# A change to a kernel

A Trainium2 kernel in raw Bass. Each change is traced through the code before it is run; then its result is given, and at the end why.

## The inputs

From the reference program:

~~~python
kernel_name = 'mk_gps_d2_gnn_r8_ed2c9f'
~~~

The reference program's inputs, by name, type and shape:

~~~text
x: float32 [1250, 512]
src: int32 [40000]
dst: int32 [40000]
L0_gnn_gamma: float32 [3, 512]
L0_gnn_beta: float32 [3, 512]
L0_gnn_W: float32 [3, 512, 512]
L0_gnn_b: float32 [3, 512]
L0_mix_Wqkv: float32 [512, 1536]
L0_mix_Wout: float32 [512, 512]
L0_mix_bout: float32 [512]
L0_ffn_gate_w: float32 [16, 512]
L0_ffn_re_w1: float32 [16, 512, 256]
L0_ffn_re_b1: float32 [16, 256]
L0_ffn_re_w2: float32 [16, 256, 512]
L0_ffn_re_b2: float32 [16, 512]
L0_ffn_se_w1: float32 [2, 512, 256]
L0_ffn_se_b1: float32 [2, 256]
L0_ffn_se_w2: float32 [2, 256, 512]
L0_ffn_se_b2: float32 [2, 512]
L1_gnn_W1: float32 [512, 1024]
L1_gnn_a_src1: float32 [4, 256]
L1_gnn_a_dst1: float32 [4, 256]
L1_gnn_b1: float32 [1024]
L1_gnn_W2: float32 [1024, 1024]
L1_gnn_a_src2: float32 [4, 256]
L1_gnn_a_dst2: float32 [4, 256]
L1_gnn_b2: float32 [1024]
L1_gnn_Wfc: float32 [1024, 512]
L1_gnn_bfc: float32 [512]
L1_mix_Wqkv: float32 [1536, 512]
L1_mix_temperature: float32 [8, 1, 1]
L1_mix_Wproj: float32 [512, 512]
L1_mix_bproj: float32 [512]
L1_ffn_gate_w: float32 [512, 16]
L1_ffn_gate_b: float32 [16]
L1_ffn_shared_w1: float32 [512, 768]
L1_ffn_shared_b1: float32 [768]
L1_ffn_shared_w2: float32 [384, 512]
L1_ffn_shared_b2: float32 [512]
L1_ffn_shared_act: float32 [5]
L1_ffn_expert_w1: float32 [16, 512, 768]
L1_ffn_expert_b1: float32 [16, 768]
L1_ffn_expert_w2: float32 [16, 384, 512]
L1_ffn_expert_b2: float32 [16, 512]
L1_ffn_expert_act: float32 [16, 5]
~~~

## The kernel

This version passes the check below. Parts that the changes do not touch are left out, as marked.

~~~python
from contextlib import ExitStack
import concourse.bass as bass
import numpy as np
from concourse import mybir
from concourse.alu_op_type import AluOpType as ALU
ACT = mybir.ActivationFunctionType
AX_X = mybir.AxisListType.X
F32 = mybir.dt.float32
F16 = mybir.dt.float16
BF16 = mybir.dt.bfloat16
I32 = mybir.dt.int32
U16 = mybir.dt.uint16
P = 128
NODES = 1250
TS = 125
NT = NODES // TS
D = 512
KT = D // P
CHUNKS = [(0, 500), (500, 500), (1000, 250)]
PAIRS = KT
EDGES = 40000
EC = 125
# ... lines 23 to 30 left out
HEADS = 4
HC = 256
class Arena:
    def __init__(self, whole, start, end):
        self.whole, self.at, self.end = whole, start, end
    def take(self, words, parts=P):
        a = self.at
        self.at += words
        assert self.at <= self.end, (self.at, self.end)
        return self.whole[0:parts, a:a + words]
# ... lines 41 to 45 left out
    def sem(name):
        taken.append(nc.alloc_semaphore(name=f"{name}_{stage}"))
        return taken[-1]
# ... lines 49 to 55 left out
    return sem
def bcast_mid(ap, n):
    return ap.unsqueeze(1).to_broadcast([ap.shape[0], n, ap.shape[1]])
# ... lines 59 to 77 stand in the diff
            pool.memset(st.tri, 0.0).then_inc(zeroed, 1)
            pool.memset(st.before, 0.0).then_inc(zeroed, 1)
            pool.wait_ge(zeroed, 3)
            pool.affine_select(out=st.before, in_=st.before, compare_op=ALU.is_ge, fill=1.0,
                               base=0, pattern=[[-1, TS]], channel_multiplier=1)
            pool.affine_select(out=st.ident, in_=st.ident, compare_op=ALU.not_equal, fill=1.0,
                               base=0, pattern=[[-1, P]], channel_multiplier=1)
            tri = st.tri.rearrange("p (e j) -> p e j", j=16)
            pool.affine_select(out=tri, in_=tri, compare_op=ALU.is_ge, fill=1.0,
                               base=0, pattern=[[-1, 16], [1, 16]], channel_multiplier=0)
            pool.iota(st.iota16, pattern=[[1, NODES]], base=0, channel_multiplier=0,
# ... lines 89 to 95 stand in the diff
            dve.memset(st.blockmask[0:64, 0:64], 1.0)
            dve.memset(st.blockmask[0:64, 64:128], 0.0)
            dve.memset(st.blockmask[64:128, 0:64], 0.0)
            dve.memset(st.blockmask[64:128, 64:128], 1.0)
def stage_layernorm(nc, st, ar, kept=None):
# ... lines 101 to 106 left out
        sem = stage_semaphores(nc, ctx)
# ... lines 108 to 110 left out
        block = ctx.enter_context(nc.Block())
# ... lines 112 to 131 left out
        def _(pe):
            for t in range(NT):
                pe.wait_ge(normed_ready, t + 1)
                if t >= 4:
                    pe.wait_ge(placed, t - 3)
                for k in range(KT):
                    last = pe.transpose(st.bank[t % 4][:, k * TS:(k + 1) * TS],
                                        normed[:, t % NB, k * P:(k + 1) * P], st.ident[0:TS, 0:TS])
                last.then_inc(turned_ready, 1)
        @block.scalar
        def _(act):
            act.wait_ge(moments_ready, NT)
            act.activation(std, moments[:, :, 1], ACT.Sqrt, bias=st.eps[0:TS, :]).then_inc(std_ready, 1)
            for t in range(NT):
                act.wait_ge(turned_ready, t + 1)
                act.copy(st.turned[:, :, t * TS:(t + 1) * TS],
                         st.bank[t % 4][:, 0:KT * TS].rearrange("p (k n) -> p k n", k=KT)).then_inc(placed, 1)
def stage_mix(nc, st, ar, wqkv, wout, bout, temperature=None):
# ... lines 150 to 167 left out
    with ExitStack() as ctx:
        sem = stage_semaphores(nc, ctx)
# ... lines 170 to 174 left out
        low_ready, exp_ready = sem("low_ready"), sem("exp_ready")
# ... lines 176 to 180 left out
        block = ctx.enter_context(nc.Block())
# ... lines 182 to 185 left out
        def _(sp):
            if relu:
                for r in range(NR):
                    if r >= 2:
                        sp.wait_ge(raw_turned, r - 1)
                    rows = wq_rows[:, r, :] if r < 3 * KT else wo_rows[:, r - 3 * KT, :]
# ... lines 192 to 204 left out
        def _(pool):
            pool.wait_ge(b_loaded, 16)
            pool.tensor_tensor(st.res3, st.res3, bcast_mid(brow, NT), ALU.add).then_inc(res_biased, 1)
# ... lines 208 to 274 left out
        def _(act):
# ... lines 276 to 281 left out
            for n, (what, i) in enumerate(products):
# ... lines 283 to 291 left out
                elif not relu:
                    rows, cn = (P, CHUNKS[pc[i][1]][1]) if what == "q" else (TS, D)
# ... lines 294 to 306 left out
        def _(dve):
            dve.memset(vals[:, :, :, P:P + 1], 1.0).then_inc(ones_set, 1)
            lows = 0
            for n, (what, i) in enumerate(products):
# ... lines 311 to 315 left out
                if what == "k":
                    rows, cn, to, ready = TS, D, keys[:, i % 2, :], keys_ready
                else:
                    p, c = pc[i]
                    c0, cn = CHUNKS[c]
                    rows, to, ready = P, qt[:, p, c0:c0 + cn], q_ready
# ... lines 322 to 335 left out
                if what == "q" and i == 0:
                    dve.wait_ge(pair_used, NT)
                    if relu:
                        dve.wait_ge(t_loaded, 16)
                        two = temp8.rearrange("p (k h) -> p h k", h=2)
                        for half in range(2):
                            rows = slice(half * 64, half * 64 + 64)
                            dve.tensor_copy(temp[rows, :], two[rows, half, :]).then_inc(temp_ready, 1)
                        dve.wait_ge(temp_ready, 2)
                    for p in range(PAIRS):
                        at = (p % 2) * (P + 1)
# ... lines 347 to 376 left out
        block = ctx.enter_context(nc.Block())
        @block.sync
        def _(sp):
            sp.dma_start(out.rearrange("(t p) d -> p t d", p=TS), st.res3).then_inc(stored, 16)
            sp.wait_ge(stored, 16)
def load_bound(eng, cell, top):
    return eng.value_load(cell, min_val=0, max_val=top)
def stage_adjacency(nc, st, ar, src, dst):
# ... lines 385 to 399 left out
    zeros = ar.take(250, EC).bitcast(BF16)
    hot_src = ar.take(GROUP * NODES // 2, EC).bitcast(BF16).rearrange("p (u n) -> p u n", u=GROUP)
# ... lines 402 to 407 stand in the diff
        edges_loaded, nodes_ready, ends_ready = sem("edges_loaded"), sem("nodes_ready"), sem("ends_ready")
        edges_turned, least_ready, step, bound_ready = (
            sem("edges_turned"), sem("least_ready"), sem("step"), sem("bound_ready"))
        iota_ready, zeros_ready, hot_ready, hot_free = (
# ... lines 412 to 418 stand in the diff
            for e, edge in enumerate((src, dst)):
                sp.dma_start(raw[:, e, 0:FULL, :],
# ... lines 421 to 426 stand in the diff
                      allow_small_or_imprecise_dtypes=True).then_inc(iota_ready, 1)
            pool.iota(tile_lo, pattern=[[1, 1]], base=0, channel_multiplier=TS,
                      allow_small_or_imprecise_dtypes=True).then_inc(iota_ready, 1)
            pool.iota(tile_hi, pattern=[[1, 1]], base=TS, channel_multiplier=TS,
                      allow_small_or_imprecise_dtypes=True).then_inc(iota_ready, 1)
            for t in range(NT):
                pool.wait_ge(rows_copied, 3 * (t + 1))
                pool.tensor_scalar(st.absent[:, t, :], rows[:, t % 2, :], 0.0, ABSENT,
                                   ALU.is_equal, ALU.mult).then_inc(absent_set, 1)
                pool.wait_ge(absent_set, t + 1)
                diag = st.absent[:, t, t * TS:(t + 1) * TS]
                pool.affine_select(out=diag, in_=diag, compare_op=ALU.not_equal, fill=0.0,
                                   base=0, pattern=[[-1, TS]], channel_multiplier=1)
# ... lines 440 to 445 stand in the diff
            dve.wait_ge(nodes_ready, 2)
            for m, op in enumerate((ALU.min, ALU.max)):
# ... lines 448 to 581 left out
def stage_graph(nc, st, ar, gamma, beta, weights, bias):
# ... lines 583 to 590 left out
    std, scale, shift = ar.take(KT), ar.take(KT), ar.take(KT)
# ... lines 592 to 599 left out
    with ExitStack() as ctx:
        sem = stage_semaphores(nc, ctx)
        w_loaded, w_used, par_loaded = sem("w_loaded"), sem("w_used"), sem("par_loaded")
        step, deg_ready, root_ready, diag_ready, row_spread, row_ready = (
            sem("step"), sem("deg_ready"), sem("root_ready"), sem("diag_ready"), sem("row_spread"), sem("row_ready"))
# ... lines 605 to 610 left out
        block = ctx.enter_context(nc.Block())
        @block.sync
        def _(sp):
            for i, v in enumerate((gamma, beta, bias)):
                sp.dma_start(par_rows[i * LK:(i + 1) * LK, :],
                             v.rearrange("l (k p) -> (l k) p", p=P)).then_inc(par_loaded, 16)
            wv = weights.rearrange("l (k p) n -> l p k n", p=P)
            sp.dma_start(w, wv[0]).then_inc(w_loaded, 16)
            with sp.Fori(1, LAYERS) as i:
                sp.wait_ge(w_used, i)
                sp.dma_start(w, wv[bass.ds(i, 1)].rearrange("a p k n -> (a p) k n")).then_inc(w_loaded, 16)
# ... lines 622 to 720 left out
        def _(act):
# ... lines 722 to 725 left out
            act.wait_ge(row_ready, 4)
            with act.Fori(0, LAYERS) as i:
# ... lines 728 to 733 left out
                for s in range(NT):
                    act.wait_ge(x_turned, i * NT + s + 1)
                    act.activation(h[:, s, :], st.bank[s % 4][0:TS, :], ACT.Copy,
                                   scale=src_norm[:, s:s + 1]).then_inc(h_ready, 1)
# ... lines 738 to 744 left out
        block = ctx.enter_context(nc.Block())
        @block.vector
        def _(dve):
            for s in range(NT):
                part = st.counts[:, s, s * TS:(s + 1) * TS]
                dve.tensor_tensor(part, part, st.ident[0:TS, 0:TS], ALU.add).then_inc(looped, 1)
            dve.wait_ge(looped, NT)
            dve.tensor_copy(st.counts16, st.counts)
class L0_EXPERTS:
    top, shared, shared_weight, swiglu = 4, 2, 0.5, False
    slots = 384
    ff, blocks, w1_cols = 256, 2, 256
    gate_w, gate_b = "L0_ffn_gate_w", None
    w1, b1, w2, b2 = "L0_ffn_re_w1", "L0_ffn_re_b1", "L0_ffn_re_w2", "L0_ffn_re_b2"
    sw1, sb1, sw2, sb2 = "L0_ffn_se_w1", "L0_ffn_se_b1", "L0_ffn_se_w2", "L0_ffn_se_b2"
class L1_EXPERTS:
    top, shared, shared_weight, swiglu = 2, 1, 1.0, True
    slots = 256
    ff, blocks, w1_cols = 384, 3, 768
    gate_w, gate_b = "L1_ffn_gate_w", "L1_ffn_gate_b"
    w1, b1, w2, b2 = "L1_ffn_expert_w1", "L1_ffn_expert_b1", "L1_ffn_expert_w2", "L1_ffn_expert_b2"
    sw1, sb1, sw2, sb2 = "L1_ffn_shared_w1", "L1_ffn_shared_b1", "L1_ffn_shared_w2", "L1_ffn_shared_b2"
    act, sact = "L1_ffn_expert_act", "L1_ffn_shared_act"
def stage_experts(nc, st, ar, kind, ins, kept):
    rt_pairs = (routed_steps(kind.top, kind.slots) + 1) // 2
    total = NE + kind.shared
    rt = State()
    rt.most_pairs = rt_pairs
    rt.combine = ar.take(NT * total, TS)
    rt.bias1 = ar.take(total * kind.w1_cols // P)
    rt.act5 = ar.take(total * 5) if kind.swiglu else None
    rt.clamps = ar.take(total * 4) if kind.swiglu else None
    rt.place = ar.take(kind.top * NT, TS).bitcast(I32).rearrange("p (k t) -> p k t", k=kind.top)
    rt.weight = ar.take(kind.top * NT, TS).rearrange("p (k t) -> p k t", k=kind.top)
    rt.expert_of = ar.take(2 * rt_pairs, TS).bitcast(I32)
# ... lines 780 to 785 stand in the diff
def stage_gates(nc, st, ar, kind, ins, rt):
    total = NE + kind.shared
    combine, bias1, act5, clamps = rt.combine, rt.bias1, rt.act5, rt.clamps
    comb = combine.rearrange("p (t e) -> p t e", t=NT)
    gw_rows = ar.take(D, NE)
# ... lines 791 to 801 left out
    SLOTS, MAX_PAIRS = kind.slots, rt.most_pairs
# ... lines 803 to 816 left out
    exps = ar.take(total * 2).rearrange("p (e m) -> p e m", m=2) if kind.swiglu else None
    with ExitStack() as ctx:
        sem = stage_semaphores(nc, ctx)
        gw_loaded, b_loaded, act_loaded, gw_turned, gw_placed = (
            sem("gw_loaded"), sem("b_loaded"), sem("act_loaded"), sem("gw_turned"), sem("gw_placed"))
        b1_turned, logits_ready, step, exp_ready, comb_ready = (
            sem("b1_turned"), sem("logits_ready"), sem("step"), sem("exp_ready"), sem("comb_ready"))
# ... lines 824 to 829 stand in the diff
        @block.sync
        def _(sp):
            if kind.gate_b:
                sp.dma_start(gw, ins[kind.gate_w].rearrange("(k p) e -> p k e", p=P)).then_inc(gw_loaded, 16)
                sp.dma_start(gb, ins[kind.gate_b].unsqueeze(0).to_broadcast([TS, NE])).then_inc(gw_loaded, 16)
                sp.dma_start(act5[:, 0:NE * 5].rearrange("p (o x) -> p o x", o=1),
                             ins[kind.act].rearrange("e a -> (e a)").unsqueeze(0).unsqueeze(0)
                             .to_broadcast([P, 1, NE * 5])).then_inc(act_loaded, 16)
                sp.dma_start(act5[:, NE * 5:],
                             ins[kind.sact].unsqueeze(0).to_broadcast([P, 5])).then_inc(act_loaded, 16)
            else:
                sp.dma_start(gw_rows, ins[kind.gate_w]).then_inc(gw_loaded, 16)
            sp.dma_start(b1_rows[0:NE * per, :], ins[kind.b1].rearrange("e (f n) -> (e f) n", n=brow_w)).then_inc(b_loaded, 16)
            sb1 = ins[kind.sb1].rearrange("(f n) -> f n", n=brow_w) if kind.swiglu else ins[kind.sb1].rearrange("e (f n) -> (e f) n", n=brow_w)
            sp.dma_start(b1_rows[NE * per:NB, :], sb1).then_inc(b_loaded, 16)
# ... lines 845 to 850 stand in the diff
            for out, by in ((levels, SLOTS), (step_no, 1), (even, 2)):
                pool.iota(out, pattern=[[by, out.shape[1]]], base=0, channel_multiplier=0,
                          allow_small_or_imprecise_dtypes=True).then_inc(iotas_ready, 1)
            pool.wait_ge(slots_known, 1)
            pool.wait_ge(st.routed_zeroed, 16)
            for k in range(kind.top):
                for t in range(NT):
                    pool.indirect_dma_start(
                        out=st.routed, out_offset=bass.IndirectOffsetOnAxis(
                            ap=rt.place[:, k, t:t + 1].bitcast(mybir.dt.uint32), axis=0),
                        in_=rt.rows[:, t, :], in_offset=None).then_inc(rt.scattered, 16)
        @block.tensor
        def _(pe):
# ... lines 864 to 890 left out
            for t in range(NT):
                c, at = t // 4, (t % 4) * TS
# ... lines 893 to 901 left out
        def _(act):
            act.wait_ge(step, 2)
            act.activation(probs, probs, ACT.Exp).then_inc(exp_ready, 1)
            if not kind.swiglu:
                act.wait_ge(soft, 5)
                act.activation(logits, logits, ACT.Exp).then_inc(exp_ready, 1)
            if kind.swiglu:
                act.wait_ge(clamp_step, 1)
                act.activation(exps, exps, ACT.Exp).then_inc(clamp_step, 1)
                act.wait_ge(clamp_step, 2)
                act.activation(exps, exps, ACT.Ln, bias=st.ones[:, 0:1]).then_inc(clamp_step, 1)
        def find_places(dve):
            done = [0]
# ... lines 915 to 954 left out
        def _(dve):
# ... lines 956 to 987 left out
            dve.tensor_scalar(mask, rank, float(kind.top), None, ALU.is_lt).then_inc(mask_ready, 1)
            dve.tensor_scalar(picked, rank, float(kind.top), None, ALU.is_lt).then_inc(soft, 1)
# ... lines 990 to 993 left out
            else:
                dve.tensor_reduce(top1, probs, AX_X, ALU.max).then_inc(soft, 1)
                dve.wait_ge(soft, 3)
                dve.tensor_tensor(logits, probs, bcast_last(top1, NE), ALU.subtract).then_inc(soft, 2)
# ... lines 998 to 1030 left out
def stage_attention(nc, st, ar, ins):
    slots_w = ar.take(5 * NT * ONCOL, TS)
    st.slots = slots_w.rearrange("p (s t d) -> p s t d", s=5, t=NT)
    region = ar.take(2 * NT * (NODES // 2))
    rows = ar.take(4 * NODES)
    st.turned = rows.rearrange("p (k n) -> p k n", k=KT)
    spare = ar.take(NODES)
# ... lines 1038 to 1043 stand in the diff
        stage_scores(nc, st, rows, spare, diag, small)
        stage_attend(nc, st, region, rows, spare, diag, small)
    stage_linear(nc, st, region, ins["L1_gnn_Wfc"], ins["L1_gnn_bfc"])
def region_views(region):
    w = region[:, 0:8 * HEADS * HC]
    at = 8 * HEADS * HC
    a_rows = region[0:TS, at:at + 2 * HEADS * HC].rearrange("p (a h c) -> p a h c", a=2, h=HEADS)
# ... lines 1051 to 1056 left out
def stage_project(nc, st, region, spare, small, weight, a_src, a_dst, bias, layer):
# ... lines 1058 to 1061 left out
    score_src, score_dst = small[0], small[1]
    with ExitStack() as ctx:
        sem = stage_semaphores(nc, ctx)
# ... lines 1065 to 1067 left out
        block = ctx.enter_context(nc.Block())
        @block.sync
        def _(sp):
            sp.dma_start(w, weight.rearrange("(k p) n -> p k n", p=P)).then_inc(w_loaded, 16)
            for i, a in enumerate((a_src, a_dst)):
                sp.dma_start(a_rows[:, i].rearrange("p h c -> p (h c)"),
                             a.rearrange("h c -> (h c)").unsqueeze(0).to_broadcast([TS, HEADS * HC])).then_inc(a_loaded, 16)
            sp.dma_start(st.brow, bias.unsqueeze(0).to_broadcast([TS, HEADS * HC])).then_inc(bias_loaded, 16)
            sp.wait_ge(bias_loaded, 16)
        @block.gpsimd
        def _(pool):
            if layer == 0:
                pool.memset(st.slots[:, :, :, HC:ONCOL], 1.0).then_inc(ones_set, 1)
# ... lines 1081 to 1127 left out
        def _(dve):
            dve.wait_ge(a_loaded, 32)
            n = 0
            for t in range(NT):
                for head in range(HEADS):
                    dve.wait_ge(half_placed, 2 * t + head // 2 + 1)
                    for a, score in enumerate((score_src, score_dst)):
                        if n >= 2:
                            dve.wait_ge(scored, n - 1)
                        dve.tensor_tensor_reduce(out=junk[:, n % 2, :], in0=st.slots[:, head + 1, t, 0:HC],
# ... lines 1138 to 1151 stand in the diff
                if t >= 1:
                    dve.wait_ge(row_ready, t)
                dve.tensor_tensor(diag.rearrange("p (h n) -> p h n", h=HEADS), bcast_mid(st.ident[0:TS, 0:TS], HEADS),
# ... lines 1155 to 1177 stand in the diff
                pe.wait_ge(diag_ready, t + 1)
                if t >= 4:
                    pe.wait_ge(row_placed, t - 3)
                pe.matmul(st.bank[t % 4][0:TS, 0:HEADS * TS], st.ones[0:TS, 0:TS], diag,
                          start=True, stop=True).then_inc(row_ready, 1)
        @block.scalar
        def _(act):
            for t in range(NT):
                act.wait_ge(row_ready, t + 1)
                act.copy(src_rows[:, :, t * TS:(t + 1) * TS],
                         st.bank[t % 4][0:TS, 0:HEADS * TS].rearrange("p (h n) -> p h n", h=HEADS)).then_inc(row_placed, 1)
def stage_attend(nc, st, region, rows, spare, diag, small):
    score_src, score_dst, top, by_one, by_fifth, fifth_src = small
    HALF = NODES // 2
    HT = NT // 2
    prob = region[0:TS, :].rearrange("p (b s n) -> p b s n", b=2, s=NT)
# ... lines 1194 to 1207 stand in the diff
                u, s = n // NT, n % NT
                d0 = (u % 2) * HALF
                part = prob[:, u % 2, s, :]
                dve.wait_ge(exp_ready, n + 1)
                dve.tensor_tensor(part, part, st.counts16[:, s, d0:d0 + HALF], ALU.mult).then_inc(prob_ready, 1)
            def spread(head):
                for j in range(6):
# ... lines 1215 to 1217 left out
                    if n >= 1:
                        dve.wait_ge(row_ready, n)
                    dve.tensor_tensor(diag[:, 0:k * TS].rearrange("p (k n) -> p k n", k=k),
                                      bcast_mid(st.ident[0:TS, 0:TS], k),
                                      bcast_last((by_one, by_fifth)[r][:, 4 * c:4 * c + k, head], TS),
                                      ALU.mult).then_inc(diag_ready, 1)
            def outputs(u):
                head, half = u // 2, u % 2
                for j in range(HT):
# ... lines 1227 to 1232 left out
                    dve.wait_ge(recip_ready, n + 1)
                    dve.scalar_tensor_tensor(out=st.slots[:, head, t, 0:HC], in0=bank[0:TS, 0:HC],
# ... lines 1235 to 1252 stand in the diff
                    spread(head + 1)
            mask_with_counts(UNITS * NT - 1)
            outputs(UNITS - 1)
        @block.scalar
        def _(act):
            def place(head):
                for j in range(6):
                    r, c0, cn = j // 3, *CHUNKS[j % 3]
# ... lines 1261 to 1271 stand in the diff
            place(0)
            for u in range(UNITS):
                head, half = u // 2, u % 2
                d0 = half * HALF
                if half == 0:
                    act.wait_ge(row_placed, 6 * (head + 1))
                for s in range(NT):
# ... lines 1279 to 1281 left out
                    act.activation(arg[:, n % 2, :], row[:, head % 2, 1, d0:d0 + HALF], ACT.Identity,
                                   bias=fifth_src[:, s, head:head + 1]).then_inc(low_ready, 1)
# ... lines 1284 to 1289 left out
        def _(pe):
            def spread(head):
                for j in range(6):
                    cn = CHUNKS[j % 3][1]
                    n = head * 6 + j
                    pe.wait_ge(diag_ready, n + 1)
                    if n >= 2:
                        pe.wait_ge(row_placed, n - 1)
                    pe.matmul(st.bank[6 + n % 2][0:TS, 0:cn], st.ones[0:TS, 0:TS], diag[:, 0:cn],
                              start=True, stop=True).then_inc(row_ready, 1)
            spread(0)
            for u in range(UNITS):
                head, half = u // 2, u % 2
# ... lines 1303 to 1313 left out
def stage_linear(nc, st, region, weight, bias):
    w_flat, a_rows, gt = region_views(region)
    w = w_flat[:, 0:8 * D].rearrange("p (k n) -> p k n", k=8)
    with ExitStack() as ctx:
        sem = stage_semaphores(nc, ctx)
# ... lines 1319 to 1321 left out
        block = ctx.enter_context(nc.Block())
        @block.sync
        def _(sp):
            sp.dma_start(st.brow[:, 0:D], bias.unsqueeze(0).to_broadcast([TS, D])).then_inc(b_loaded, 16)
            sp.dma_start(w, weight.rearrange("(k p) n -> p k n", p=P)).then_inc(w_loaded, 16)
        @block.gpsimd
        def _(pool):
            pool.wait_ge(b_loaded, 16)
            pool.tensor_tensor(st.res3, st.res3, bcast_mid(st.brow[:, 0:D], NT), ALU.add).then_inc(res_biased, 1)
# ... lines 1331 to 1352 left out
        def _(act):
            for t in range(NT):
                for c in range(2):
                    act.wait_ge(tile_turned, 2 * t + c + 1)
                    if t >= 2:
                        act.wait_ge(y_ready, t - 1)
                    act.activation(gt[:, t % 2, 4 * c:4 * c + 4, :],
                                   st.bank[4 + 2 * (t % 2) + c][:, 0:4 * TS].rearrange("p (k n) -> p k n", k=4),
                                   ACT.Relu).then_inc(tile_placed, 1)
        @block.vector
        def _(dve):
            dve.wait_ge(res_biased, 1)
            for t in range(NT):
                dve.wait_ge(y_ready, t + 1)
                dve.tensor_tensor(st.res3[:, t, :], st.res3[:, t, :], st.bank[t % 2][0:TS, :],
                                  ALU.add).then_inc(y_added, 1)
# ... lines 1369 to 1376 stand in the diff
        gate = ar.take(2 * 500).rearrange("p (b n) -> p b n", b=2)
        up = ar.take(2 * 500).rearrange("p (b n) -> p b n", b=2)
# ... lines 1379 to 1382 left out
    STEPS = NC * F
    fc = [(c, f) for c in range(NC) for f in range(F)]
    HR = 0 if kind.swiglu else 1
# ... lines 1386 to 1393 stand in the diff
            sem("gate_low"), sem("gate_ready"), sem("sig_ready"), sem("up_low"), sem("up_done"), sem("mixed"))
# ... lines 1395 to 1412 stand in the diff
                    if kind.swiglu:
                        wv = w1[b].rearrange("p k (f x m) -> p k f m x", f=F, m=2)
# ... lines 1415 to 1418 left out
                    else:
                        for k in range(KT):
# ... lines 1421 to 1427 stand in the diff
                    for f in range(F):
                        last = pe.matmul(st.bank[6 + t % 2][0:TS, :], hid[b][:, f, t * TS:(t + 1) * TS],
                                         w2[b][:, f, :], start=(f == 0), stop=(f == F - 1))
# ... lines 1431 to 1438 left out
        def _(act):
            def expert(n, b, i):
# ... lines 1441 to 1445 left out
                act.copy(own[:, b, :], act5[:, (NE + n) * 5:(NE + n) * 5 + 1] if kind.swiglu else
                         bias1[:, (NE + n) * F:(NE + n) * F + F]).then_inc(own_set, 1)
                act.wait_ge(own_set, n + 1)
                for m, (c, f) in enumerate(fc):
                    c0, cn = CHUNKS[c]
                    if kind.swiglu:
                        act.wait_ge(gate_ready, n * STEPS + (m + 1))
                        act.wait_ge(mixed, n * STEPS + (m + 1))
                        act.activation(sig[:, m % 2, 0:cn], gate[:, m % 2, 0:cn], ACT.Sigmoid,
                                       scale=own[:, b, 0:1]).then_inc(sig_ready, 1)
# ... lines 1456 to 1470 left out
        def _(dve):
            def hidden(n, b, i):
                for m, (c, f) in enumerate(fc):
                    c0, cn = CHUNKS[c]
                    G, U, S = (x[:, m % 2, 0:cn] for x in (gate, up, sig))
                    done = n * STEPS + (m + 1)
                    dve.wait_ge(up_ready, done)
                    dve.wait_ge(mixed, done)
# ... lines 1479 to 1484 left out
                    dve.wait_ge(gate_low, done)
                    dve.tensor_scalar(G, G, cl[:, 0, bass.ds((NE + n) * 2, 1)], None, ALU.max).then_inc(gate_ready, 1)
                    dve.wait_ge(up_low, done)
# ... lines 1488 to 1513 left out
def stage_routed(nc, st, ar, kind, ins, rt):
    F, W, SLOTS = kind.blocks, kind.w1_cols, kind.slots
    H = SLOTS // P
    rows = [ar.take(H * D).rearrange("p (h d) -> p h d", h=H) for _ in range(2)]
    xt = [ar.take(KT * SLOTS).rearrange("p (k n) -> p k n", k=KT) for _ in range(2)]
    w1 = [ar.take(KT * W).rearrange("p (k n) -> p k n", k=KT) for _ in range(2)]
    w2 = [ar.take(F * D).rearrange("p (f n) -> p f n", f=F) for _ in range(2)]
# ... lines 1521 to 1525 left out
    M = 2 if kind.swiglu else 1
# ... lines 1527 to 1535 left out
    with ExitStack() as ctx:
        sem = stage_semaphores(nc, ctx)
        rows_loaded = [sem("rows_loaded_even"), sem("rows_loaded_odd")]
        w1_loaded = [sem("w1_loaded_even"), sem("w1_loaded_odd")]
        w2_loaded = [sem("w2_loaded_even"), sem("w2_loaded_odd")]
# ... lines 1541 to 1551 left out
        block = ctx.enter_context(nc.Block())
# ... lines 1553 to 1576 left out
        def _(pool):
            pool.wait_ge(all_made, 1)
            last = pairs(pool)
            for b in range(2):
                pool.wait_ge(y_stored[b], last * 16 + 16)
            pool.nop().then_inc(seen, 1)
            for n in range(NT * kind.top):
                t, k = n // kind.top, n % kind.top
                if n >= BACKS:
                    pool.wait_ge(added, n - BACKS + 1)
                pool.indirect_dma_start(
                    out=back[n % BACKS], out_offset=None, in_=st.routed,
                    in_offset=bass.IndirectOffsetOnAxis(ap=rt.place[:, k, t:t + 1].bitcast(mybir.dt.uint32), axis=0)
                    ).then_inc(gathered[n % BACKS], 16)
        @block.tensor
        def _(pe):
# ... lines 1593 to 1604 left out
            with pe.Fori(0, pairs(pe)) as i:
                for b in range(2):
# ... lines 1607 to 1610 left out
                    for f in range(F):
                        at = 2 + M * ((b * F + f) % 2)
# ... lines 1613 to 1630 left out
        def _(act):
# ... lines 1632 to 1644 left out
            with act.Fori(0, pairs(act)) as i:
                for b in range(2):
                    g = i * 2 + b
                    act.wait_ge(own_set, (g + 1) * OWN)
                    for f in range(F):
                        if kind.swiglu:
                            act.wait_ge(gate_ready, g * F + (f + 1))
                            act.wait_ge(mixed, g * F + (f + 1))
                            act.activation(sig[(b * F + f) % 2], gate[(b * F + f) % 2], ACT.Sigmoid,
                                           scale=own_act[b][:, 0:1]).then_inc(sig_ready, 1)
                        else:
                            act.wait_ge(up_ready, g * F + (f + 1))
                            act.activation(hid[b][:, f, :], st.bank[2 + (b * F + f) % 2][:, 0:SLOTS], ACT.Gelu,
                                           bias=own_bias[b][:, 0, f:f + 1]).then_inc(hid_ready, 1)
                            act.wait_ge(hid_ready, g * F + (f + 1))
# ... lines 1660 to 1673 left out
        def _(dve):
            def swiglu_block(g, b, f):
                n, at = g * F + f, (b * F + f) % 2
# ... lines 1677 to 1697 left out
            with dve.Fori(0, pairs(dve)) as i:
                for b in range(2):
# ... lines 1700 to 1703 left out
                    dve.tensor_copy(own_bias[b], bias1[:, :, bass.ds(e * F, F)]).then_inc(own_set, 1)
                    if kind.swiglu:
                        dve.tensor_copy(own_act[b], rt.act5[:, bass.ds(e * 5, 5)]).then_inc(own_set, 1)
# ... lines 1707 to 1710 left out
                        dve.wait_ge(hid_ready, g * F + F)
                        dve.nop().then_inc(own_free, 1)
            for n in range(NT * kind.top):
                t, k = n // kind.top, n % kind.top
                dve.wait_ge(gathered[n % BACKS], 16 * (n // BACKS + 1))
                if k:
# ... lines 1717 to 1723 stand in the diff
        whole = ctx.enter_context(nc.sbuf_tensor("arena", [P, words], F32))
        st = State()
        st.bank = [ctx.enter_context(nc.psum_tensor(f"bank{i}", [P, 512], F32)) for i in range(8)]
        st.bank = [b[:, :] for b in st.bank]
        held = Arena(whole, 0, DYN)
        st.res3 = held.take(NT * D, TS).rearrange("p (t d) -> p t d", d=D)
        st.ident = held.take(P)
        st.ones = held.take(P)
        st.blockmask = held.take(P)
        st.tri = held.take(256, TS)
        st.eps, st.eps6 = held.take(1), held.take(1)
        st.inv = held.take(2, TS)
# ... lines 1736 to 1742 stand in the diff
        st.routed = nc.dram_tensor("routed_rows", (SLOT_ROWS, D), F32, kind="Internal").ap()
        st.routed_zeroed = nc.alloc_semaphore(name="routed_zeroed")
        stage_setup(nc, st, ins["x"])
        ar = Arena(whole, DYN, words)
        st.counts_words = ar.take(NT * NODES, TS)
        st.counts = st.counts_words.rearrange("p (t n) -> p t n", t=NT)
        st.turned = ar.take(KT * NODES).rearrange("p (k n) -> p k n", k=KT)
# ... lines 1750 to 1787 left out
    def take(self, words, parts=P):
        for a in self.parts:
            if a.at + words <= a.end:
                return a.take(words, parts)
        raise AssertionError("no room")
# ... lines 1793 to 1805 left out
~~~

## The check

Each version is built for the chip and then run in the instruction-level simulator with its race detector on. The run must end, and the outputs must be finite and agree with the reference within bounds. A version can fail by a data race, a semaphore race, a deadlock, NaN or inf, wrong values, a read of memory that it has not written, or a refusal by the build. The simulator fills memory that was never written with NaN and refuses most reads of bytes that still belong to an earlier tile.

## Change 1, to the kernel above

~~~diff
--- before.py
+++ after.py
@@ -59,19 +59,14 @@
 def bcast_last(ap, n):
     return ap.unsqueeze(2).to_broadcast([ap.shape[0], ap.shape[1], n])
 def stage_setup(nc, st, x):
-    zeros = st.zeros
-    repeat = st.routed.shape[0] // P
     with ExitStack() as ctx:
         sem = stage_semaphores(nc, ctx)
-        x_loaded, zeroed, zeros_ready = sem("x_loaded"), sem("zeroed"), sem("zeros_ready")
+        x_loaded, zeroed = sem("x_loaded"), sem("zeroed")
         block = ctx.enter_context(nc.Block())
         @block.sync
         def _(sp):
             sp.dma_start(st.res3, x.rearrange("(t p) d -> p t d", p=TS)).then_inc(x_loaded, 16)
             sp.wait_ge(x_loaded, 16)
-            sp.wait_ge(zeros_ready, 1)
-            sp.dma_start(st.routed.rearrange("(r p) d -> p r d", p=P),
-                         zeros.unsqueeze(1).to_broadcast([P, repeat, D])).then_inc(st.routed_zeroed, 16)
         @block.gpsimd
         def _(pool):
             pool.memset(st.ident, 0.0).then_inc(zeroed, 1)
@@ -89,7 +84,6 @@
                       allow_small_or_imprecise_dtypes=True)
         @block.vector
         def _(dve):
-            dve.memset(zeros, 0.0).then_inc(zeros_ready, 1)
             dve.memset(st.ones, 1.0)
             dve.memset(st.eps, EPS)
             dve.memset(st.eps6, 1e-6)
@@ -402,6 +396,7 @@
     hot_dst = ar.take(GROUP * 64, EC).bitcast(BF16).rearrange("p (u n) -> p u n", u=GROUP)
     rows = ar.take(2 * NODES, TS).rearrange("p (b n) -> p b n", b=2)
     parts = ar.take(NT * 3, TS).rearrange("p (t c) -> p t c", t=NT)
+    blank = ar.take(D)
     BIG = 4096.0
     with ExitStack() as ctx:
         sem = stage_semaphores(nc, ctx)
@@ -412,7 +407,7 @@
             sem("iota_ready"), sem("zeros_ready"), sem("hot_ready"), sem("hot_free"))
         rows_summed, rows_copied, rows_turned, counts_placed = (
             sem("rows_summed"), sem("rows_copied"), sem("rows_turned"), sem("counts_placed"))
-        absent_set = sem("absent_set")
+        absent_set, blank_set = sem("absent_set"), sem("blank_set")
         block = ctx.enter_context(nc.Block())
         @block.sync
         def _(sp):
@@ -421,6 +416,11 @@
                              edge[0:FULL * P * EC].rearrange("(j c p) -> c j p", c=P, p=EC)).then_inc(edges_loaded, 16)
                 sp.dma_start(raw[0:REST, e, FULL, :],
                              edge[FULL * P * EC:EDGES].rearrange("(c p) -> c p", p=EC)).then_inc(edges_loaded, 16)
+            sp.wait_ge(blank_set, 1)
+            sp.dma_start(st.routed.rearrange("(r p) d -> p r d", p=P),
+                         blank.unsqueeze(1).to_broadcast([P, st.routed.shape[0] // P, D])
+                         ).then_inc(st.routed_zeroed, 16)
+            sp.wait_ge(st.routed_zeroed, 16)
         @block.gpsimd
         def _(pool):
             pool.iota(group_no, pattern=[[1, NG]], base=0, channel_multiplier=0,
@@ -440,6 +440,7 @@
         @block.vector
         def _(dve):
             dve.memset(zeros, 0.0).then_inc(zeros_ready, 1)
+            dve.memset(blank, 0.0).then_inc(blank_set, 1)
             dve.wait_ge(edges_loaded, 64)
             dve.tensor_copy(nodes[:, :, 0:FULL, :], raw[:, :, 0:FULL, :]).then_inc(nodes_ready, 1)
             dve.tensor_copy(nodes[0:REST, :, FULL, :], raw[0:REST, :, FULL, :]).then_inc(nodes_ready, 1)
@@ -780,6 +781,8 @@
     rt.pairs = ar.take(1, TS).bitcast(I32)
     rt.scattered = nc.alloc_semaphore(name=f"scattered_{kind.top}")
     rt.rows = kept
+    rt.shared_w1 = [ar.take(KT * kind.w1_cols).rearrange("p (k n) -> p k n", k=KT) for _ in range(kind.shared)]
+    rt.shared_w2 = [ar.take(kind.blocks * D).rearrange("p (f n) -> p f n", f=kind.blocks) for _ in range(kind.shared)]
     stage_gates(nc, st, Arena(ar.whole, ar.at, ar.end), kind, ins, rt)
     stage_shared(nc, st, Arena(ar.whole, ar.at, ar.end), kind, ins, rt)
     stage_routed(nc, st, SplitArena(ar.whole, [(DYN, DYN + KT * NODES + NT * D), (ar.at, ar.end)]), kind, ins, rt)
@@ -824,6 +827,7 @@
         shared_set, comb_turned, comb_placed, y_ready, y_added = (
             sem("shared_set"), sem("comb_turned"), sem("comb_placed"), sem("y_ready"), sem("y_added"))
         soft, clamp_step, chain = sem("soft"), sem("clamp_step"), sem("chain")
+        shared_loaded = sem("shared_loaded")
         counted, iotas_ready, mask_ready, slots_known = (
             sem("counted"), sem("iotas_ready"), sem("mask_ready"), sem("slots_known"))
         block = ctx.enter_context(nc.Block())
@@ -845,6 +849,13 @@
             sp.dma_start(b2[0:NE, :], ins[kind.b2]).then_inc(b_loaded, 16)
             sb2 = ins[kind.sb2].unsqueeze(0) if kind.swiglu else ins[kind.sb2]
             sp.dma_start(b2[NE:total, :], sb2).then_inc(b_loaded, 16)
+            for n in range(kind.shared):
+                s1, s2 = ins[kind.sw1], ins[kind.sw2]
+                if not kind.swiglu:
+                    s1, s2 = s1[n], s2[n]
+                sp.dma_start(rt.shared_w1[n], s1.rearrange("(k p) n -> p k n", p=P)).then_inc(shared_loaded, 16)
+                sp.dma_start(rt.shared_w2[n], s2.rearrange("(k p) n -> p k n", p=P)).then_inc(shared_loaded, 16)
+            sp.wait_ge(shared_loaded, 32 * kind.shared)
         @block.gpsimd
         def _(pool):
             pool.memset(comb[:, :, NE:total], kind.shared_weight).then_inc(shared_set, 1)
@@ -1038,6 +1049,8 @@
     st.brow = ar.take(HEADS * HC, TS)
     diag = ar.take(4 * TS, TS)
     small = [ar.take(NT * HEADS, TS).rearrange("p (t h) -> p t h", t=NT) for _ in range(6)]
+    st.half_row, st.half_top = ar.take(NODES // 2, TS), ar.take(2 * NT, TS).rearrange("p (r t) -> p r t", r=2)
+    st.score_rows = nc.dram_tensor("score_rows", (1, HEADS * NODES), F32, kind="Internal").ap()
     for layer in range(2):
         a_src, a_dst, bias = (ins[f"L1_gnn_{w}{layer + 1}"] for w in ("a_src", "a_dst", "b"))
         stage_project(nc, st, region, spare, small, ins[f"L1_gnn_W{layer + 1}"], a_src, a_dst, bias, layer)
@@ -1138,14 +1151,29 @@
                                                  in1=a_rows[:, a, head, :], scale=1.0, scalar=0.0, op0=ALU.mult,
                                                  op1=ALU.add, accum_out=score[:, t, head:head + 1]).then_inc(scored, 1)
                         n += 1
+def shifts_of_head(dve, step, done, head, small):
+    score_src, score_dst, top, by_one, by_fifth, fifth_src = (a[:, :, head] for a in small)
+    dve.tensor_tensor(top, top, score_dst, ALU.add).then_inc(step, 1)
+    dve.wait_ge(step, done + 1)
+    dve.scalar_tensor_tensor(out=top, in0=top, scalar=0.2, in1=top, op0=ALU.mult, op1=ALU.max).then_inc(step, 1)
+    dve.wait_ge(step, done + 2)
+    dve.tensor_tensor(by_one, score_dst, top, ALU.subtract).then_inc(step, 1)
+    dve.scalar_tensor_tensor(out=by_fifth, in0=score_dst, scalar=0.2, in1=top,
+                             op0=ALU.mult, op1=ALU.subtract).then_inc(step, 1)
+    dve.wait_ge(step, done + 4)
 def stage_scores(nc, st, rows, spare, diag, small):
     score_src, score_dst, top, by_one, by_fifth, fifth_src = small
     src_rows = rows[0:TS, :].rearrange("p (h n) -> p h n", h=HEADS)
     with ExitStack() as ctx:
         sem = stage_semaphores(nc, ctx)
-        diag_ready, row_ready, row_placed, top_ready, step = (
-            sem("diag_ready"), sem("row_ready"), sem("row_placed"), sem("top_ready"), sem("step"))
+        diag_ready, row_ready, row_placed, top_ready, step, rows_stored = (
+            sem("diag_ready"), sem("row_ready"), sem("row_placed"), sem("top_ready"), sem("step"), sem("rows_stored"))
         block = ctx.enter_context(nc.Block())
+        @block.sync
+        def _(sp):
+            sp.wait_ge(row_placed, NT)
+            sp.dma_start(st.score_rows, rows[0:1, :]).then_inc(rows_stored, 16)
+            sp.wait_ge(rows_stored, 16)
         @block.vector
         def _(dve):
             for t in range(NT):
@@ -1155,23 +1183,16 @@
                                   bcast_last(score_src[:, t, :], TS), ALU.mult).then_inc(diag_ready, 1)
             dve.wait_ge(row_placed, NT)
             n = 0
-            for head in range(HEADS):
-                for t in range(NT):
-                    if n >= 1:
-                        dve.wait_ge(top_ready, n)
-                    dve.tensor_tensor_reduce(out=spare[0:TS, :], in0=src_rows[:, head, :], in1=st.absent[:, t, :],
-                                             scale=1.0, scalar=-3e38, op0=ALU.add, op1=ALU.max,
-                                             accum_out=top[:, t, head:head + 1]).then_inc(top_ready, 1)
-                    n += 1
+            for t in range(NT):
+                if n >= 1:
+                    dve.wait_ge(top_ready, n)
+                dve.tensor_tensor_reduce(out=spare[0:TS, :], in0=src_rows[:, 0, :], in1=st.absent[:, t, :],
+                                         scale=1.0, scalar=-3e38, op0=ALU.add, op1=ALU.max,
+                                         accum_out=top[:, t, 0:1]).then_inc(top_ready, 1)
+                n += 1
             dve.wait_ge(top_ready, n)
-            dve.tensor_tensor(top, top, score_dst, ALU.add).then_inc(step, 1)
             dve.tensor_scalar(fifth_src, score_src, 0.2, None, ALU.mult)
-            dve.wait_ge(step, 1)
-            dve.scalar_tensor_tensor(out=top, in0=top, scalar=0.2, in1=top, op0=ALU.mult, op1=ALU.max).then_inc(step, 1)
-            dve.wait_ge(step, 2)
-            dve.tensor_tensor(by_one, score_dst, top, ALU.subtract)
-            dve.scalar_tensor_tensor(out=by_fifth, in0=score_dst, scalar=0.2, in1=top,
-                                     op0=ALU.mult, op1=ALU.subtract)
+            shifts_of_head(dve, step, 0, 0, small)
         @block.tensor
         def _(pe):
             for t in range(NT):
@@ -1194,14 +1215,44 @@
     row = rows[0:TS, :].rearrange("p (b r n) -> p b r n", b=2, r=2)
     arg = spare[0:TS, :].rearrange("p (b n) -> p b n", b=2)
     UNITS = 2 * HEADS
+    POOL_PARTS = ((1, 3, 5, 7, 9), (1, 5))
     with ExitStack() as ctx:
         sem = stage_semaphores(nc, ctx)
         diag_ready, row_ready, row_placed = sem("diag_ready"), sem("row_ready"), sem("row_placed")
         low_ready, arg_ready, exp_ready, prob_ready = (
             sem("low_ready"), sem("arg_ready"), sem("exp_ready"), sem("prob_ready"))
         out_ready, recip_ready, out_placed = sem("out_ready"), sem("recip_ready"), sem("out_placed")
+        arg_ready_pool = sem("arg_ready_pool")
+        on_pool = lambda n: n % NT in POOL_PARTS[n // NT % 2]
+        def wait_args(eng, n):
+            by_pool = sum(on_pool(m) for m in range(n))
+            eng.wait_ge(arg_ready, n - by_pool)
+            if by_pool:
+                eng.wait_ge(arg_ready_pool, by_pool)
+        half_loaded, top_ready, step = sem("half_loaded"), sem("top_ready"), sem("step")
         inv = st.inv
+        unused = st.iota16.bitcast(F32)
+        absent = st.absent.rearrange("p t (r n) -> p t r n", r=2)
         block = ctx.enter_context(nc.Block())
+        def make_arg(eng, n, ready):
+            head, half, s = n // NT // 2, n // NT % 2, n % NT
+            eng.wait_ge(low_ready, n + 1)
+            eng.scalar_tensor_tensor(out=arg[:, n % 2, :], in0=row[:, head % 2, 0, half * HALF:(half + 1) * HALF],
+                                     scalar=score_src[:, s, head:head + 1], in1=arg[:, n % 2, :],
+                                     op0=ALU.add, op1=ALU.max).then_inc(ready, 1)
+        @block.gpsimd
+        def _(pool):
+            for n in range(UNITS * NT):
+                if on_pool(n):
+                    make_arg(pool, n, arg_ready_pool)
+        @block.sync
+        def _(sp):
+            for m in range(2 * (HEADS - 1)):
+                if m >= 1:
+                    sp.wait_ge(top_ready, m * NT)
+                at = NODES + m * HALF
+                sp.dma_start(st.half_row, st.score_rows[:, at:at + HALF].to_broadcast([TS, HALF])
+                             ).then_inc(half_loaded, 16)
         @block.vector
         def _(dve):
             def mask_with_counts(n):
@@ -1235,18 +1286,38 @@
                                              scalar=inv[:, n % 2:n % 2 + 1],
                                              in1=st.brow[:, head * HC:(head + 1) * HC],
                                              op0=ALU.mult, op1=ALU.add).then_inc(out_placed, 1)
+            def tops(head, m):
+                r, t = m // NT, m % NT
+                n = (head - 1) * 2 * NT + m
+                if t == 0:
+                    dve.wait_ge(half_loaded, 16 * ((head - 1) * 2 + r + 1))
+                if n >= 1:
+                    dve.wait_ge(top_ready, n)
+                dve.tensor_tensor_reduce(out=unused, in0=st.half_row, in1=absent[:, t, r, :], scale=1.0,
+                                         scalar=-3e38, op0=ALU.add, op1=ALU.max,
+                                         accum_out=st.half_top[:, r, t:t + 1]).then_inc(top_ready, 1)
+            turns = [3, 3, 2, 2, 0, 3, 3, 2, 2, 0]
             spread(0)
             for u in range(UNITS):
                 head, half = u // 2, u % 2
                 d0 = half * HALF
+                m = 0
                 for s in range(NT):
                     n = u * NT + s
-                    dve.wait_ge(low_ready, n + 1)
-                    dve.scalar_tensor_tensor(out=arg[:, n % 2, :], in0=row[:, head % 2, 0, d0:d0 + HALF],
-                                             scalar=score_src[:, s, head:head + 1], in1=arg[:, n % 2, :],
-                                             op0=ALU.add, op1=ALU.max).then_inc(arg_ready, 1)
+                    if not on_pool(n):
+                        make_arg(dve, n, arg_ready)
                     if n >= 1:
                         mask_with_counts(n - 1)
+                    if half == 0 and head + 1 < HEADS:
+                        for _ in range(turns[s]):
+                            tops(head + 1, m)
+                            m += 1
+                if half == 0 and head + 1 < HEADS:
+                    dve.wait_ge(top_ready, (head + 1) * 2 * NT)
+                    dve.tensor_tensor(top[:, :, head + 1], st.half_top[:, 0, :], st.half_top[:, 1, :],
+                                      ALU.max).then_inc(step, 1)
+                    dve.wait_ge(step, head * 5 + 1)
+                    shifts_of_head(dve, step, head * 5 + 1, head + 1, small)
                 if u >= 1:
                     outputs(u - 1)
                 if half == 0 and head + 1 < HEADS:
@@ -1261,11 +1332,11 @@
                     n = head * 6 + j
                     act.wait_ge(row_ready, n + 1)
                     if head >= 2:
-                        act.wait_ge(arg_ready, (head - 1) * 2 * NT)
+                        wait_args(act, (head - 1) * 2 * NT)
                     act.copy(row[:, head % 2, r, c0:c0 + cn], st.bank[6 + n % 2][0:TS, 0:cn]).then_inc(row_placed, 1)
             def exponent(n):
                 u, s = n // NT, n % NT
-                act.wait_ge(arg_ready, n + 1)
+                wait_args(act, n + 1)
                 if u >= 2 and s == 0:
                     act.wait_ge(out_ready, (u - 1) * HT)
                 act.activation(prob[:, u % 2, s, :], arg[:, n % 2, :], ACT.Exp).then_inc(exp_ready, 1)
@@ -1369,8 +1440,7 @@
 def stage_shared(nc, st, ar, kind, ins, rt):
     total, F = NE + kind.shared, kind.blocks
     combine, bias1, act5, clamps = rt.combine, rt.bias1, rt.act5, rt.clamps
-    w1 = [ar.take(KT * kind.w1_cols).rearrange("p (k n) -> p k n", k=KT) for _ in range(2)]
-    w2 = [ar.take(F * D).rearrange("p (f n) -> p f n", f=F) for _ in range(2)]
+    w1, w2 = rt.shared_w1, rt.shared_w2
     hid = [ar.take(F * NODES).rearrange("p (f n) -> p f n", f=F) for _ in range(2)]
     own = ar.take(2 * (1 if kind.swiglu else F)).rearrange("p (b f) -> p b f", b=2)
     if kind.swiglu:
@@ -1386,8 +1456,6 @@
     UB = 3 if kind.swiglu else 6
     with ExitStack() as ctx:
         sem = stage_semaphores(nc, ctx)
-        w1_loaded = [sem("w1_loaded_even"), sem("w1_loaded_odd")]
-        w2_loaded = [sem("w2_loaded_even"), sem("w2_loaded_odd")]
         weights_used, hid_free = sem("weights_used"), sem("hid_free")
         up_ready, up_free, hid_ready = sem("up_ready"), sem("up_free"), sem("hid_ready")
         gate_low, gate_ready, sig_ready, up_low, up_done, mixed = (
@@ -1395,18 +1463,9 @@
         down_ready, down_added, own_set, own_free = (
             sem("down_ready"), sem("down_added"), sem("own_set"), sem("own_free"))
         block = ctx.enter_context(nc.Block())
-        @block.sync
-        def _(sp):
-            for n in range(kind.shared):
-                s1, s2 = ins[kind.sw1], ins[kind.sw2]
-                if not kind.swiglu:
-                    s1, s2 = s1[n], s2[n]
-                sp.dma_start(w1[n], s1.rearrange("(k p) n -> p k n", p=P)).then_inc(w1_loaded[n], 16)
-                sp.dma_start(w2[n], s2.rearrange("(k p) n -> p k n", p=P)).then_inc(w2_loaded[n], 16)
         @block.tensor
         def _(pe):
             def expert(n, b, i):
-                pe.wait_ge(w1_loaded[b], (i + 1) * 16)
                 for m, (c, f) in enumerate(fc):
                     c0, cn = CHUNKS[c]
                     pe.wait_ge(up_free, n * STEPS + (m + 1))
@@ -1421,7 +1480,6 @@
                             last = pe.matmul(st.bank[m % UB][:, 0:cn], w1[b][:, k, f * P:(f + 1) * P],
                                              st.turned[:, k, c0:c0 + cn], start=(k == 0), stop=(k == KT - 1))
                     last.then_inc(up_ready, 1)
-                pe.wait_ge(w2_loaded[b], (i + 1) * 16)
                 for t in range(NT):
                     pe.wait_ge(hid_ready, n * STEPS + (F * (t // 4 + 1) + HR))
                     pe.wait_ge(down_added, n * NT + (t + 1))
@@ -1717,7 +1775,7 @@
                     dve.wait_ge(added, n)
                 dve.scalar_tensor_tensor(out=st.res3[:, t, :], in0=back[n % BACKS], scalar=rt.weight[:, k, t:t + 1],
                                          in1=st.res3[:, t, :], op0=ALU.mult, op1=ALU.add).then_inc(added, 1)
-DYN = 19552
+DYN = 19040
 def build(nc, ins, out, stop=99):
     with ExitStack() as ctx:
         words = 53200
@@ -1736,7 +1794,7 @@
         st.iota16 = held.take(NODES // 2, EC).bitcast(F16)
         st.absent = held.take(NT * NODES // 2, TS).bitcast(BF16).rearrange("p (t n) -> p t n", t=NT)
         st.counts16 = held.take(NT * NODES // 2, TS).bitcast(U16).rearrange("p (t n) -> p t n", t=NT)
-        st.before, st.zeros = held.take(TS, TS), held.take(D)
+        st.before = held.take(TS, TS)
         SLOT_ROWS = max(kind.slots * (2 * ((routed_steps(kind.top, kind.slots) + 1) // 2) + 1)
                         for kind in (L0_EXPERTS, L1_EXPERTS))
         SLOT_ROWS = -(-SLOT_ROWS // P) * P
~~~

### Trace

1. Hunks in order.
   - `stage_setup`: drops the zeros memset, the DMA into `st.routed` and `zeros_ready`.
   - `stage_adjacency`: `blank` (512 words), `blank_set`, the routed DMA and its wait.
   - `stage_experts`: `rt.shared_w1`, `rt.shared_w2`.
   - `stage_gates`: `shared_loaded`, loads of the shared weights.
   - `stage_attention`: `st.half_row`, `st.half_top`, DRAM `score_rows`.
   - `shifts_of_head`, and `stage_scores`: only head 0's tops, plus a store of row 0.
   - `stage_attend`: some `make_arg` calls on Pool, `wait_args`, half-row loads, `tops` for later heads.
   - `stage_shared`: loads and load waits removed.
   - `DYN` 19552 to 19040, `st.zeros` gone.

2. Held space: 5120 (`res3`) + 128·3 + 256 + 2 + 2 = 5764; + 625 + 6250 + 6250 = 18889; + 125 = 19014 words, under 19040. The old sum, 19526 under 19552, agrees.

3. Attention space: slots 50·ONCOL, region 12500, rows 5000, spare 1250, brow 1024, diag 500, small 240, new 625 + 20. Without slots that is 21159; from 19040 it reaches 40199. The limit 53200 leaves 13001 words for slots, 52004 bytes. ONCOL is not printed; 257 (HC plus a ones column) needs 12850 words, ending at 53049, and even 260 ends at 53199. The remainder is 151 words, 604 bytes, at 257. It fits if the arena starts at DYN, which line 1037 onward implies because no retained tensor would have fitted before either.

4. Who zeroes `st.routed`? `dve.memset(blank, 0.0).then_inc(blank_set, 1)` precedes `sp.wait_ge(blank_set, 1)`, and `sp.wait_ge(st.routed_zeroed, 16)` ends the queue. Pool in gates still waits for 16 before scattering. The source repeats by broadcast, which the Trainium skill's DMA page permits. `blank` adds 512 words where DYN fell by 512, so this arena's end is where it was. The call site is left out; adjacency produces the counts and must precede the L1 graph, and a later run would hang gates. `counts_words` is taken straight after setup, which supports an early call.

5. Shared weights. L0: two of 4·256 = 1024 and two of 2·512 = 1024, 4096 words. L1: 3072 + 1536 = 4608 words. They are taken from `ar` before `Arena(ar.whole, ar.at, ar.end)`, so no gates or shared scratch overlaps them. The increments are two 16s per expert, and `sp.wait_ge(shared_loaded, 32 * kind.shared)` waits 64 for L0 and 32 for L1, the full sums. DMA completion at the full count means landed data. The PE reads occur in the later Block, so the removed waits `w1_loaded[b]` and `w2_loaded[b]` are covered. L1 has shared = 1, so only index 0 is reached.

6. Does routed still fit? Its first part is 10120 words. If `ar` follows that region at 29160, about 24040 words remain, less 4608 and a few hundred. L1's printed takes are 2·1024 + 2·1024 + 2·3072 + 2·1536 = 13312, plus unseen hid, gate and back buffers of some thousands. Roughly 29000 are available in total. Gates' own takes are mostly left out; printed ones are small.

7. `stage_scores`. ACT fills `src_rows` and raises `row_placed` to 10; SP waits 10, stores `rows[0:1, :]`, 5000 words, laid out head by head, into (1, 5000), then waits 16. The ones-matrix matmul puts the same row on every partition, so partition 0 is representative. DVE only reads rows concurrently. The head-0 reductions reach `top_ready` 10, waited. `shifts_of_head(..., 0, 0)`: add gives step 1, wait 1; in-place gives 2, wait 2; by_one and by_fifth give 4, wait 4. Every read after a write has its semaphore, one of the cures that the Trainium skill's VectorE page names for such a read on one engine. `fifth_src` is written whole, with the Block end before ACT reads it.

8. Half-row loads. SP m = 0 reads at 1250, head 1 first half; m = 1 waits `top_ready` 10 and reads at 1875; m = 5 waits 50 and reads 4375 to 5000, the end. DVE for head 1, r = 0 waits 16; r = 1 waits 32; head 3, r = 1 waits 16·6 = 96. Can two DMAs mix counts on `half_loaded`? Load m+1 is issued only after ten reductions, which themselves followed load m's full count. The overwrite of `half_row` also follows its last reader. Closed both ways.

9. `tops` counts. `turns` sums to 3+3+2+2+0+3+3+2+2+0 = 20, equal to 2·NT. n runs 0–19, 20–39, 40–59; waits n precede each, ordering the writes to `unused`. `st.iota16` of 1250 fp16 bitcasts to 625 fp32, exactly HALF, on 125 partitions. Is iota16 needed after this? It serves adjacency's one-hot node comparison; gates have their own `levels`. The absent view [125,10,2,625] matches the half row.

10. Merge. Head 0 waits `top_ready` 20, writes `top[:, :, 1]`, step 1, waits 1; the shifts go 2, 3, 5 against waits 2, 3, 5. Head 1 starts at 6 and waits 6; head 2 waits 11 and ends at 15. `half_top` is rewritten only after step was waited. `spread(head + 1)` follows, reading completed columns. Max of two half maxima is the old maximum.

11. Pool split. Even units: s = 1,3,5,7,9; odd units: s = 1,5. Per head 7 on Pool, 13 on DVE. `wait_args(act, 1)`: DVE 1, Pool none. `wait_args(act, 2)`: DVE 1, Pool 1. For 20: DVE 13, Pool 7. For 80: DVE 52, Pool 28. The two semaphores have one incrementing engine each, so no other increment can meet either wait. A single shared semaphore would have been ambiguous; this is not one.

12. Buffer reuse. Pool writes `arg[:, n % 2, :]` after `low_ready` n+1. ACT's exponent reads it after both counts, and its later low write of n+2 follows that exponent; lines 1279 to 1281 hold any WAR wait and are left out, but the dependency goes through ACT's own exponent as before. Row reuse: `place(2)` waits args 0–19 from both engines. Pool reads SBUF only, same partitions, so each Q7 core uses its own lanes. `scalar_tensor_tensor` on Pool: the Trainium skill does not say it is refused there.

13. Can the order stall? Pool needs only `low_ready`. DVE's `mask_with_counts(n-1)` needs exp n-1, which needs arg n-1 from Pool or DVE, already earlier in each queue. SP needs tops from DVE, whose loads were issued at count 0 or the preceding ten. `outputs(u-1)` keeps its place after the unit's masks. No cycle appears.

14. Weighing. No fault is met. The riskiest new access is Pool's in-place arg update read by ACT, closed by `eng.wait_ge(arg_ready_pool, by_pool)`. Residual risk lies in Pool operand legality, the tight attention arena, and unseen gates takes. The forecast is a pass.

Verdict before the run: it passes the check (chance of passing: 85 in 100).

### Result

The version was refused by the build.

~~~text
ValueError: I-6971: Engine Pool is invalid for TensorScalarPtr instruction. Must be DVE. A scalar_tensor_tensor runs only on the Vector engine (DVE), and the compiler refuses the program. Use nc.vector.scalar_tensor_tensor
  line 1058, in stage_attention: stage_attend(nc, st, region, rows, spare, diag, small)
  line 1243, in stage_attend: @block.gpsimd
  line 1247, in _: make_arg(pool, n, arg_ready_pool)
  line 1240, in make_arg: eng.scalar_tensor_tensor(out=arg[:, n % 2, :], in0=row[:, head % 2, 0, half * HALF:(half + 1) * HALF],
~~~

## Trying a fix

Steps 11 and 14 move the argument work and leave its legality open; the build refuses it. `make_arg(pool, n, arg_ready_pool)` emits `eng.scalar_tensor_tensor`, a TensorScalarPtr instruction that only DVE may run, and change 1 added that call on Pool. Seven of each head's 20 arguments are affected: five in the even unit and two in the odd one. A repair that keeps these 28 arguments on Pool needs instructions it accepts. `tensor_tensor` already runs there, so an add with the score column broadcast, followed by a maximum, gives the same value. `arg` holds the low branch until the maximum, so the sum needs 625 other words, and the arena has no such room left. The slot `prob[:, u % 2, s, :]` is free until the same n's Exp overwrites it, provided that Pool waits for `out_ready` as ACT does. The maximum also needs a semaphore wait on the add. No other printed Pool call has this slip.

~~~diff
--- before.py
+++ after.py
@@ -1223,5 +1223,5 @@
             sem("low_ready"), sem("arg_ready"), sem("exp_ready"), sem("prob_ready"))
         out_ready, recip_ready, out_placed = sem("out_ready"), sem("recip_ready"), sem("out_placed")
-        arg_ready_pool = sem("arg_ready_pool")
+        arg_ready_pool, sum_ready = sem("arg_ready_pool"), sem("sum_ready")
         on_pool = lambda n: n % NT in POOL_PARTS[n // NT % 2]
         def wait_args(eng, n):
@@ -1243,7 +1243,20 @@
         @block.gpsimd
         def _(pool):
+            made = 0
             for n in range(UNITS * NT):
                 if on_pool(n):
-                    make_arg(pool, n, arg_ready_pool)
+                    u, s = n // NT, n % NT
+                    head, d0 = u // 2, (u % 2) * HALF
+                    total = prob[:, u % 2, s, :]
+                    if u >= 2:
+                        pool.wait_ge(out_ready, (u - 1) * HT)
+                    pool.wait_ge(low_ready, n + 1)
+                    pool.tensor_tensor(total, row[:, head % 2, 0, d0:d0 + HALF],
+                                       score_src[:, s, head:head + 1].to_broadcast([TS, HALF]),
+                                       ALU.add).then_inc(sum_ready, 1)
+                    made += 1
+                    pool.wait_ge(sum_ready, made)
+                    pool.tensor_tensor(arg[:, n % 2, :], total, arg[:, n % 2, :],
+                                       ALU.max).then_inc(arg_ready_pool, 1)
         @block.sync
         def _(sp):
~~~

Pool now issues only `tensor_tensor`, and `arg_ready_pool` still rises once per argument, 28 in all, so `wait_args` keeps its counts. ACT writes Exp into the borrowed slot only after that increment. Pool's `out_ready` count is the one ACT already waits for, so no new cycle should form. The risks are Pool refusing a maximum or the inner broadcast, and left-out lines of the attention or expert stages hiding a second fault. A pass is likely. Chance of passing: 79 in 100.

The patched version was refused by the build.

~~~text
AssertionError: tensor_tensor on nc.gpsimd: max with in0 dt.float32, in1 dt.float32 and out dt.float32 has no Pool-engine datapath: with a floating-point out the Pool engine runs only pow, or add, subtract and mult on floating-point inputs (neuron-cc: NCC_IBIR766 "the Pool engine only supports pow/add/subtract/mult for float TensorTensor", or NCC_IXCG966 / NCC_IXCG083 when in0 is a 32- or 64-bit integer); use nc.vector.tensor_tensor
  line 1848, in build: stage_attention(nc, st, Arena(whole, DYN, words), ins)
  line 1058, in stage_attention: stage_attend(nc, st, region, rows, spare, diag, small)
  line 1243, in stage_attend: @block.gpsimd
  line 1259, in _: pool.tensor_tensor(arg[:, n % 2, :], total, arg[:, n % 2, :],
~~~

### A second try, on top of the first

The first fault is gone: the build passed the broadcast add and stopped one instruction later. The first patch fell short in its choice of operation. The message puts line 1259 at `pool.tensor_tensor(arg[:, n % 2, :], total, arg[:, n % 2, :],` with `ALU.max`, and on float inputs with a float output Pool runs only add, subtract and mult, besides pow. All 28 Pool arguments reach it. The repair has to form the same maximum without a `tensor_tensor` with `ALU.max` on Pool. With a the sum and b the low branch, max(a, b) is b + relu(a - b). Pool can subtract and add. ACT runs `ACT.Relu` elsewhere, and it already consumes each argument in `exponent`, so it can clamp the difference in the borrowed `prob` slot. Every handover needs a count: two Pool increments before the Relu, one ACT increment after it.

~~~diff
--- before.py
+++ after.py
@@ -1223,5 +1223,5 @@
             sem("low_ready"), sem("arg_ready"), sem("exp_ready"), sem("prob_ready"))
         out_ready, recip_ready, out_placed = sem("out_ready"), sem("recip_ready"), sem("out_placed")
-        arg_ready_pool, sum_ready = sem("arg_ready_pool"), sem("sum_ready")
+        arg_ready_pool, sum_ready, lift_ready = sem("arg_ready_pool"), sem("sum_ready"), sem("lift_ready")
         on_pool = lambda n: n % NT in POOL_PARTS[n // NT % 2]
         def wait_args(eng, n):
@@ -1256,7 +1256,9 @@
                                        ALU.add).then_inc(sum_ready, 1)
                     made += 1
-                    pool.wait_ge(sum_ready, made)
+                    pool.wait_ge(sum_ready, 2 * made - 1)
+                    pool.tensor_tensor(total, total, arg[:, n % 2, :], ALU.subtract).then_inc(sum_ready, 1)
+                    pool.wait_ge(lift_ready, made)
                     pool.tensor_tensor(arg[:, n % 2, :], total, arg[:, n % 2, :],
-                                       ALU.max).then_inc(arg_ready_pool, 1)
+                                       ALU.add).then_inc(arg_ready_pool, 1)
         @block.sync
         def _(sp):
@@ -1350,4 +1352,7 @@
             def exponent(n):
                 u, s = n // NT, n % NT
+                if on_pool(n):
+                    act.wait_ge(sum_ready, 2 * sum(on_pool(m) for m in range(n + 1)))
+                    act.activation(prob[:, u % 2, s, :], prob[:, u % 2, s, :], ACT.Relu).then_inc(lift_ready, 1)
                 wait_args(act, n + 1)
                 if u >= 2 and s == 0:
~~~

Pool issues only float add and subtract now. The k-th Pool argument raises `sum_ready` to 2k, ACT then raises `lift_ready` to k, and Pool raises `arg_ready_pool` to k before ACT's Exp overwrites the slot. ACT wrote the low branch before it enters `exponent(n)`, so no cycle should form. The subtract and add round slightly differently from a maximum, well within likely bounds. Left-out ACT lines and stages not yet built remain the main risk. Chance of passing: 80 in 100.

The patched version passed the check.

The run confirms that the build accepts Pool's float add and subtract, and that the counts and values hold in the simulator; the patched version was not run on a chip. The patch cures the fault and keeps all 28 parts on Pool. Each now takes three Pool instructions and one more handover to ACT, since a Relu must run between the subtract and the last add. DVE's `tensor_tensor` could take the maximum instead.

## Why change 1 failed

The rule that decides the case comes from the build's message: a `scalar_tensor_tensor` is accepted only on the Vector engine. Before the change this operation stood in the vector block, which is why the earlier kernel built.

The second refusal gives a further rule, on the operation and dtype: with a floating-point output, a Pool `tensor_tensor` has no maximum. Pool's printed `tensor_tensor` calls in the earlier kernel all use `ALU.add`.

On a chip. The build refuses this version, so no program exists and nothing reaches a chip.

The trace in hindsight. Step 12 went wrong. It reached the right instruction and let it stand without any ground that Pool accepts it. Step 14's "No fault is met" is false for the same reason; that step left "Pool operand legality" as residual risk and still forecast a pass.

The printed code gave grounds for doubt. In the printed Pool blocks the elementwise calls are `tensor_tensor` with `ALU.add` and `tensor_scalar` with immediate scalars, while each printed `scalar_tensor_tensor` was on `dve` before the change. The new call also has a per-partition pointer scalar, `score_src[:, s, head:head + 1]`, together with a second tensor input, and it uses `ALU.max`, which no printed Pool call used.

Steps 2 and 11 recount correctly: 19014 held words, and 28 Pool plus 52 Vector parts among the first 80. Neither bears on the refusal: the held space is taken before the refused call in the build, and the waits matter only in a run, which this version never reached. The patched version keeps the Pool split of step 11 and passes.

To carry over. When a change moves a compute call to another engine through a parameter such as `eng`, check that exact instruction form, with its operation and dtypes, against that engine before tracing any semaphores.
